# A change to a kernel

A Trainium2 kernel in raw Bass. Each change is traced through the code before it is run; then its result is given, and at the end why.

## The inputs

From the reference program:

~~~python
kernel_name = 'mk_macaron_d1_jaxref_r8_b9f0d4'
~~~

The reference program's inputs, by name, type and shape:

~~~text
L0_attn_x: float32 [4, 512, 128]
L0_attn_Wq: float32 [128, 128]
L0_attn_Wv: float32 [128, 128]
L0_attn_Wo: float32 [128, 128]
L0_attn_Wg: float32 [128, 128]
L0_attn_beta: float32 [16]
L0_attn_ln_gamma: float32 [128]
L0_attn_ln_beta: float32 [128]
L0_ffn_w_router: float32 [128, 8]
L0_ffn_w1: float32 [8, 128, 512]
L0_ffn_b1: float32 [8, 512]
L0_ffn_w2: float32 [8, 512, 128]
L0_ffn_b2: float32 [8, 128]
~~~

## The kernel

This version passes the check below. Lines that stand in the diff are not repeated here, as marked.

~~~python
from contextlib import ExitStack
import concourse.bass as bass
from concourse import mybir
ALU = mybir.AluOpType
ACT = mybir.ActivationFunctionType
AX_X = mybir.AxisListType.X
F32 = mybir.dt.float32
F16 = mybir.dt.float16
I32 = mybir.dt.int32
P = 128
H = 128
T = 2048
NT = T // P
SEQ = 512
NG = T // SEQ
TG = SEQ // P
E = 8
F = 512
FC = F // P
NJ = NT + E - 1
# ... lines 21 to 28 stand in the diff
    with ExitStack() as ctx:
        def sb(name, shape, dt=F32):
            return ctx.enter_context(nc.sbuf_tensor(name, shape, dt))
        def bank(name):
            return ctx.enter_context(nc.psum_tensor(name, [P, 512], F32))
        def sem(name):
# ... lines 35 to 44 stand in the diff
        XN = sb("XN", [P, NT, H])
        XNT = sb("XNT", [P, NG, SEQ])
        W1 = sb("W1", [P, E, W1C])
        W2 = sb("W2", [P, E, FC * H])
        B2 = sb("B2", [P, E, H])
        AW = sb("AW", [P, A_END])
        CST = sb("CST", [P, C_END])
        ident = CST[:, C_ID:C_ID + P]
        bns = sb("bns", [P, TG, 6])
        mv = sb("mv", [P, NT, 2])
# ... lines 55 to 95 stand in the diff
        decay_t = sb("decay_t", [P, 1])
        decay = sb("decay", [P, 1])
        decay_row = sb("decay_row", [P, SEQ])
        gb_half = sb("gb_half", [P, 2])
        state = sb("state", [P, 2, SEQ])
        yq = sb("yq", [P, 2, SEQ])
        th = sb("th", [P, 2, SEQ])
        gate2 = sb("gate2", [P, 2, SEQ])
        sq = sb("sq", [P, 2, SEQ])
        dg = sb("dg", [P, 2, SEQ])
        bg = sb("bg", [P, 2, SEQ])
        vary = sb("vary", [P, 2, TG])
        rstd_y = sb("rstd_y", [P, 2, TG])
        psT = [bank("psT0"), bank("psT1")]
        psH = [bank("psH0"), bank("psH1")]
        psY = [bank("psY0"), bank("psY1")]
        psR = bank("psR")
        psX = bank("psX")
        psV, psQ, psG, psD = psH[0], psH[1], psY[0], psY[1]
        x_in = sems("x_in", NG)
        w1_in, w2_in, b2_in, aw_in, cst_in = sem("w1_in"), sem("w2_in"), sem("b2_in"), sem("aw_in"), sem("cst_in")
        order = sem("order")
        nh_set = sem("nh_set")
        var_sb, rstd_sb, xn_sb = sems("var_sb", 3), sems("rstd_sb", 3), sems("xn_sb", 3)
        xt_ps, xt_sb = sems("xt_ps", 3), sems("xt_sb", 3)
# ... lines 121 to 126 stand in the diff
        xg_ps, xg_sb, w1_sb, h_ps = sems("xg_ps", 2), sems("xg_sb", 2), sems("w1_sb", 2), sems("h_ps", 2)
        h_sb, y_ps, y_sb = sems("h_sb", 2), sems("y_ps", 2), sems("y_sb", 2)
        dt_sb, decay_sb = sem("dt_sb"), sem("decay_sb")
        v_ps, q_ps, g_ps, scan_sb, yq_sb = sem("v_ps"), sem("q_ps"), sem("g_ps"), sem("scan_sb"), sem("yq_sb")
        d_ps, th_sb, gate_sb, sq_sb, dg_sb, bg_sb = (sem("d_ps"), sem("th_sb"), sem("gate_sb"), sem("sq_sb"),
                                                     sem("dg_sb"), sem("bg_sb"))
        vy_ps, o_ps, vy_sb, ry_sb, x2_sb = sem("vy_ps"), sem("o_ps"), sem("vy_sb"), sem("ry_sb"), sem("x2_sb")
        fin_sb, done = sem("fin_sb"), sem("done")
        def ring_count(j, r):
            return (j - r) * (16 // RING) + 16
        def ring_total(r):
            return 16 * len(range(r, NJ, RING))
        block = ctx.enter_context(nc.Block())
        @block.sync
        def _(sp):
            for g in range(NG):
                sp.dma_start(X[:, g * TG:(g + 1) * TG, :], x_rows[:, g * TG:(g + 1) * TG, :]).then_inc(x_in[g], 16)
                if g == 0:
                    sp.dma_start(CST[:, :], const).then_inc(cst_in, 16)
                    sp.dma_start(AW[:, :], attn).then_inc(aw_in, 16)
# ... lines 147 to 166 stand in the diff
            sp.wait_ge(done, 16 * NG)
        @block.gpsimd
        def _(pool):
            nc.gpsimd.memset(neg_half[:, :], -0.5).then_inc(nh_set, 1)
            pool.wait_ge(nh_set, 1)
# ... lines 172 to 215 stand in the diff
                act.wait_ge(xt_ps[n], g + 1)
                nc.scalar.copy(XNT[:, g, :], psT[g % 2][:, :]).then_inc(xt_sb[n], 1)
# ... lines 218 to 235 stand in the diff
            def square(b):
                act.wait_ge(d_ps, b + 1)
                nc.scalar.activation(sq[:, b % 2, :], psD[:, :], ACT.Square).then_inc(sq_sb, 1)
            def beta_gate(b):
                act.wait_ge(gate_sb, b + 1)
                nc.scalar.activation(bg[:, b % 2, :], gate2[:, b % 2, :], ACT.Copy,
                                     scale=gb_half[:, 1:2]).then_inc(bg_sb, 1)
            act.wait_ge(aw_in, 16)
            nc.scalar.activation(decay_t[:, :], AW[:, A_DECAY:A_DECAY + 1], ACT.Tanh, scale=0.5).then_inc(dt_sb, 1)
            for g in range(NG):
                evacuate(0, g)
# ... lines 247 to 282 stand in the diff
                pe.wait_ge(cnt_sb[k], 1)
# ... lines 284 to 289 stand in the diff
                                            start=(t == 0), stop=(t == NT - 1))
                last.then_inc(row_ps[k], 1)
# ... lines 292 to 302 stand in the diff
                    pe.wait_ge(y_sb[k], j - 1)
                e = pe.value_load(expert_of_tile[0:1, bass.ds(j, 1)], min_val=0, max_val=E - 1)
                for c in range(FC):
                    pe.wait_ge(h_sb[k], j * FC + (c + 1))
                    last = nc.tensor.matmul(psY[u][:, 0:H], hid[:, u, c * P:(c + 1) * P],
                                            W2[:, bass.ds(e, 1), c * H:(c + 1) * H].rearrange("p e n -> p (e n)"),
                                            start=(c == 0), stop=(c == FC - 1))
                last.then_inc(y_ps[k], 1)
            def ffn(k):
                pe.wait_ge(exp_sb[k], 1)
                turn(k, 0, 0)
                turn(k, 1, 1)
# ... lines 315 to 321 stand in the diff
                end = (NJ - 2) - (NJ - 2) % RING
                with pe.Fori(1, end // RING) as q:
                    for r in range(RING):
# ... lines 325 to 331 stand in the diff
                pe.wait_ge(xt_sb[1], b + 1)
                for bank_, col, sem_, free in ((psV, A_V, v_ps, scan_sb), (psQ, A_Q, q_ps, yq_sb),
                                               (psG, A_G, g_ps, gate_sb)):
                    if b:
                        pe.wait_ge(free, b)
                    nc.tensor.matmul(bank_[:, :], AW[:, col:col + H], XNT[:, b, :],
                                     start=True, stop=True).then_inc(sem_, 1)
            def centre(b):
                pe.wait_ge(yq_sb, b + 1)
                if b:
                    pe.wait_ge(dg_sb, b)
                nc.tensor.matmul(psD[:, :], CST[:, C_CENTER:C_CENTER + P], yq[:, b % 2, :],
# ... lines 344 to 349 stand in the diff
                last.then_inc(vy_ps, 1)
                if b:
                    pe.wait_ge(x2_sb, b)
                pe.wait_ge(dg_sb, b + 1)
                for i in range(TG):
                    nc.tensor.matmul(psR[:, i * P:(i + 1) * P], dg[:, b % 2, i * P:(i + 1) * P],
                                     AW[:, A_O:A_O + H], start=True, stop=True)
                pe.wait_ge(bg_sb, b + 1)
                for i in range(TG):
                    last = nc.tensor.matmul(psX[:, i * P:(i + 1) * P], bg[:, b % 2, i * P:(i + 1) * P],
                                            AW[:, A_O:A_O + H], start=True, stop=True)
# ... lines 361 to 392 stand in the diff
        def _(dve):
            steps = [0]
            def step(ins):
                steps[0] += 1
                ins.then_inc(order, 1)
                dve.wait_ge(order, steps[0])
            def over(ap, n):
                return ap.unsqueeze(2).broadcast_to([ap.shape[0], ap.shape[1], n])
            def rows(ap, n):
                return ap.unsqueeze(1).broadcast_to([ap.shape[0], n, ap.shape[1]])
            v = nc.vector
            def ln_stats(n, g):
                for i in range(TG):
                    last = v.bn_stats(bns[:, i, :], X[:, g * TG + i, :])
                step(last)
# ... lines 408 to 413 stand in the diff
                dve.wait_ge(rstd_sb[n], g + 1)
                for t in range(g * TG, (g + 1) * TG):
# ... lines 416 to 476 stand in the diff
                    dve.wait_ge(y_out[k][r], ring_count(j, r) - 16)
                dve.wait_ge(y_ps[k], j + 1)
                v.tensor_tensor(ys[:, r, :], psY[r % 2][:, 0:H],
# ... lines 480 to 504 stand in the diff
                return last
            def ffn_then_stats(b):
                step(add_ffn(0, b))
                ln_stats(1, b)
            def attend(b):
                u = b % 2
                dve.wait_ge(v_ps, b + 1)
                v.tensor_tensor_scan(state[:, u, :], decay_row[:, :], psV[:, :], 0.0,
                                     ALU.mult, ALU.add).then_inc(scan_sb, 1)
                dve.wait_ge(scan_sb, b + 1)
                dve.wait_ge(q_ps, b + 1)
                v.tensor_tensor(yq[:, u, :], psQ[:, :], state[:, u, :], ALU.mult).then_inc(yq_sb, 1)
                dve.wait_ge(th_sb, b + 1)
                v.scalar_tensor_tensor(gate2[:, u, :], th[:, u, :], 1.0, psG[:, :], ALU.add,
                                       ALU.mult).then_inc(gate_sb, 1)
                dve.wait_ge(gate_sb, b + 1)
                dve.wait_ge(d_ps, b + 1)
                dve.wait_ge(sq_sb, b + 1)
                v.scalar_tensor_tensor(dg[:, u, :], psD[:, :], gb_half[:, 0:1], gate2[:, u, :], ALU.mult,
                                       ALU.mult).then_inc(dg_sb, 1)
            def var_y(b):
                dve.wait_ge(vy_ps, b + 1)
                v.tensor_scalar(vary[:, b % 2, :], psT[b % 2][:, 0:TG], 1.0 / H, EPS, ALU.mult,
                                ALU.add).then_inc(vy_sb, 1)
            def add_attention(b):
                dve.wait_ge(o_ps, b + 1)
                dve.wait_ge(ry_sb, b + 1)
                for i in range(TG):
                    t = b * TG + i
                    last = v.scalar_tensor_tensor(X[:, t, :], psR[:, i * P:(i + 1) * P], rstd_y[:, b % 2, i:i + 1],
                                                  X[:, t, :], ALU.mult, ALU.add)
                step(last)
                chunk = X[:, b * TG:(b + 1) * TG, :].rearrange("p t h -> p (t h)")
# ... lines 538 to 556 stand in the diff
            ffn(0)
# ... lines 558 to 585 stand in the diff
                add_ffn(1, g).then_inc(fin_sb, 1)
def kernel(**inputs):
    import numpy as np
    import concourse.bacc as bacc
    from concourse.bass_utils import run_bass_kernel_spmd
    a = {n: np.asarray(v) for n, v in inputs.items()}
    w1 = a["L0_ffn_w1"].transpose(1, 0, 2)
    b1 = a["L0_ffn_b1"].reshape(E, FC, P).transpose(2, 0, 1)
    w2 = a["L0_ffn_w2"].reshape(E, FC, P, H).transpose(2, 0, 1, 3)
    attn = np.concatenate([a["L0_attn_Wq"].T, a["L0_attn_Wv"].T, a["L0_attn_Wg"].T, a["L0_attn_Wo"].T,
                           a["L0_attn_ln_gamma"][:, None], a["L0_attn_ln_beta"][:, None],
                           np.repeat(a["L0_attn_beta"], H // a["L0_attn_beta"].shape[0])[:, None],
                           a["L0_ffn_w_router"]], axis=1)
    const = np.zeros((P, C_END), np.float32)
    const[:, C_ID:C_ID + P] = np.eye(P)
    const[:, C_TRI:C_TRI + P] = np.triu(np.ones((P, P)), 1)
    const[:, C_ONE:C_ONE + P] = 1.0
    const[:, C_CENTER:C_CENTER + P] = np.eye(P) - 1.0 / H
# ... lines 604 to 610 stand in the diff
        "w2": np.ascontiguousarray(w2.reshape(P, E * F)),
        "b2": np.ascontiguousarray(a["L0_ffn_b2"].reshape(E * H)),
        "attn": np.ascontiguousarray(attn),
        "const": const,
    }
    nc = bacc.Bacc("TRN2", target_bir_lowering=False, num_devices=1)
    args = [nc.dram_tensor(n, v.shape, mybir.dt.from_np(v.dtype), kind="ExternalInput").ap()
            for n, v in arrays.items()]
    out = nc.dram_tensor("out", (T, H), F32, kind="ExternalOutput").ap()
    program(nc, *args, out)
    r = run_bass_kernel_spmd(nc, [arrays], core_ids=[0])
    return r.results[0]["out"].reshape(a["L0_attn_x"].shape)
~~~

## The check

Each version is built for the chip and then run in the instruction-level simulator with its race detector on. The run must end, and the outputs must be finite and agree with the reference within bounds. A version can fail by a data race, a semaphore race, a deadlock, NaN or inf, wrong values, a read of memory that it has not written, or a refusal by the build. The simulator fills memory that was never written with NaN and refuses most reads of bytes that still belong to an earlier tile.

## Change 1, to the kernel above

~~~diff
--- before.py
+++ after.py
@@ -21,8 +21,10 @@
 RING = 4
 W1C = F + FC
 EPS = 1e-5
+ROUND = 1.5 * 2.0 ** 23
 C_ID, C_TRI, C_ONE, C_CENTER, C_IOTA, C_DEC, C_MASK, C_TOK = 0, 128, 256, 384, 512, 640, 648, 776
-C_END = C_TOK + NT
+C_LANE = C_TOK + NT
+C_END = C_LANE + 1
 A_Q, A_V, A_G, A_O, A_GAMMA, A_BETA, A_DECAY, A_ROUTER = 0, 128, 256, 384, 512, 513, 514, 515
 A_END = A_ROUTER + E
 def program(nc, x, w1, w2, b2, attn, const, out):
@@ -35,10 +37,10 @@
             return ctx.enter_context(nc.semaphore(name))
         def sems(name, n):
             return [sem(f"{name}{i}") for i in range(n)]
-        xn_dram = nc.dram_tensor("xn_rows", [T, H], F32, kind="Internal").ap()
-        y_dram = nc.dram_tensor("y_slots", [NJ * P, H], F32, kind="Internal").ap()
-        xn_rows = xn_dram.rearrange("(p t) h -> p t h", t=NT)
-        y_rows = y_dram.rearrange("(j p) h -> p j h", p=P)
+        xn_dram = nc.dram_tensor("xn_rows", [T + P, H], F32, kind="Internal").ap()
+        y_dram = nc.dram_tensor("y_rows", [T, H], F32, kind="Internal").ap()
+        xn_rows = xn_dram[0:T, :].rearrange("(p t) h -> p t h", t=NT)
+        y_rows = y_dram.rearrange("(p t) h -> p t h", t=NT)
         x_rows = x.rearrange("(t p) h -> p t h", p=P)
         out_rows = out.rearrange("(t p) h -> p t h", p=P)
         X = sb("X", [P, NT, H])
@@ -55,41 +57,41 @@
         vare = sb("vare", [P, NT])
         rstd = sb("rstd", [P, NT])
         neg_half = sb("neg_half", [P, TG])
+        nmr = sb("nmr", [P, NT])
+        nmean = sb("nmean", [P, NT])
+        iota16 = sb("iota16", [P, P], F16)
+        tok_i = sb("tok_i", [P, NT], I32)
+        logits = sb("logits", [P, NT, E])
         rmax = sb("rmax", [P, NT])
         z = sb("z", [P, NT, E])
         ez = sb("ez", [P, NT, E])
         ssum = sb("ssum", [P, NT])
-        rsum = sb("rsum", [P, NT])
-        prob = sb("prob", [P, NT, E])
-        pmax = sb("pmax", [P, NT])
+        prob = sb("prob", [P, NT])
         half_w = sb("half_w", [P, NT])
         key = sb("key", [P, NT, E])
         kmax = sb("kmax", [P, NT])
         oh = sb("oh", [P, E, NT])
         cnt = sb("cnt", [P, E])
         run = sb("run", [P, E, NT])
-        tot_i = sb("tot_i", [P, E], I32)
-        tiles_i = sb("tiles_i", [P, E], I32)
-        tiles_f = sb("tiles_f", [P, E])
-        end_t = sb("end_t", [P, E])
-        base_t = sb("base_t", [P, E])
-        base_s = sb("base_s", [P, E])
+        part = sb("part", [P, 2 * E, NT])
+        tiles_r = sb("tiles_r", [P, E])
+        tiles = sb("tiles", [P, 1 + E])
+        ends = sb("ends", [P, 1 + E])
+        base = sb("base", [P, E])
         slot_f = sb("slot_f", [P, NT])
         slot_i = sb("slot_i", [P, NT], I32)
         lane_i = sb("lane_i", [P, NT], I32)
         tile_i = sb("tile_i", [P, NT], I32)
-        lane_f = sb("lane_f", [P, NT])
-        tile_f = sb("tile_f", [P, NT])
         lane_oh = sb("lane_oh", [P, NT, P], F16)
-        tile_oh = sb("tile_oh", [P, NT, NJ])
         tile_tok = sb("tile_tok", [P, NT, NJ], F16)
+        unused = sb("unused", [P, NJ])
         row_of_slot = sb("row_of_slot", [P, NJ], I32)
         past = sb("past", [P, NJ, E])
         exp_f = sb("exp_f", [P, NJ])
         expert_of_tile = sb("expert_of_tile", [P, NJ], I32)
         xg = sb("xg", [P, RING, H])
-        xgt = sb("xgt", [P, 2, P])
-        w1c = sb("w1c", [P, 2, W1C])
+        xgt = sb("xgt", [P, RING, P])
+        w1c = sb("w1c", [P, RING, W1C])
         hid = sb("hid", [P, 2, F])
         ys = sb("ys", [P, RING, H])
         yt = sb("yt", [P, NT, H])
@@ -121,6 +123,8 @@
         logit_ps, z_sb, ez_sb, cnt_sb = sems("logit_ps", 2), sems("z_sb", 2), sems("ez_sb", 2), sems("cnt_sb", 2)
         pref_ps, hot_sb, row_ps, row_sb = sems("pref_ps", 2), sems("hot_sb", 2), sems("row_ps", 2), sems("row_sb", 2)
         exp_sb, xn_out = sems("exp_sb", 2), sems("xn_out", 2)
+        logit_sb, slot_sb, tile_sb = sems("logit_sb", 2), sems("slot_sb", 2), sems("tile_sb", 2)
+        pow_sb, spare_out, tok_sb = sem("pow_sb"), sem("spare_out"), sem("tok_sb")
         xg_in = [sems(f"xg_in{k}_", RING) for k in range(2)]
         y_out = [sems(f"y_out{k}_", RING) for k in range(2)]
         yt_in = [sems(f"yt_in{k}_", NG) for k in range(2)]
@@ -147,20 +151,18 @@
             sp.dma_start(W1[:, :, :].rearrange("p e n -> p (e n)"), w1).then_inc(w1_in, 16)
             sp.dma_start(W2[:, :, :].rearrange("p e n -> p (e n)"), w2).then_inc(w2_in, 16)
             sp.dma_start(B2[:, :, :].rearrange("p e n -> p (e n)"), b2.partition_broadcast(P)).then_inc(b2_in, 16)
+            sp.wait_ge(cst_in, 16)
+            sp.dma_start(xn_dram[T:T + P, :], ident).then_inc(spare_out, 16)
             for k in range(2):
                 for g in range(NG):
                     sp.wait_ge(xn_sb[2 * k], g + 1)
                     sp.dma_start(xn_rows[:, g * TG:(g + 1) * TG, :],
                                  XN[:, g * TG:(g + 1) * TG, :]).then_inc(xn_out[k], 16)
-                def store(j, r):
-                    sp.wait_ge(y_sb[k], j + 1)
-                    sp.dma_start(y_rows[:, bass.ds(j, 1), :].rearrange("p j h -> p (j h)"),
-                                 ys[:, r, :]).then_inc(y_out[k][r], 16)
-                with sp.Fori(0, NJ // RING) as q:
-                    for r in range(RING):
-                        store(q * RING + r, r)
-                for j in range(NJ - NJ % RING, NJ):
-                    store(j, j % RING)
+                for r in range(RING):
+                    sp.wait_ge(y_out[k][r], ring_total(r))
+                for g in range(NG):
+                    sp.dma_start(yt[:, g * TG:(g + 1) * TG, :],
+                                 y_rows[:, g * TG:(g + 1) * TG, :]).then_inc(yt_in[k][g], 16)
             for g in range(NG):
                 sp.wait_ge(fin_sb, g + 1)
                 sp.dma_start(out_rows[:, g * TG:(g + 1) * TG, :], X[:, g * TG:(g + 1) * TG, :]).then_inc(done, 16)
@@ -172,44 +174,49 @@
             def rsqrt_x(n, g):
                 c = slice(g * TG, (g + 1) * TG)
                 pool.wait_ge(var_sb[n], g + 1)
-                nc.gpsimd.tensor_tensor(rstd[:, c], vare[:, c], neg_half[:, :], ALU.pow).then_inc(rstd_sb[n], 1)
+                nc.gpsimd.tensor_tensor(rstd[:, c], vare[:, c], neg_half[:, :], ALU.pow).then_inc(pow_sb, 1)
+                pool.wait_ge(pow_sb, n * NG + g + 1)
+                nc.gpsimd.tensor_tensor(nmr[:, c], nmean[:, c], rstd[:, c], ALU.mult).then_inc(rstd_sb[n], 1)
             def rsqrt_y(b):
                 pool.wait_ge(vy_sb, b + 1)
                 nc.gpsimd.tensor_tensor(rstd_y[:, b % 2, :], vary[:, b % 2, :], neg_half[:, :],
                                         ALU.pow).then_inc(ry_sb, 1)
-            def gather_slots(k):
+            def tile_hots(k):
+                pool.wait_ge(slot_sb[k], 1)
+                for t in range(NT):
+                    last = nc.gpsimd.tensor_scalar(tile_tok[:, t, :], iota16[:, 0:NJ], tile_i[:, t:t + 1],
+                                                   tok_i[:, t:t + 1], ALU.is_equal, ALU.mult)
+                last.then_inc(tile_sb[k], 1)
+            def ffn(k):
                 pool.wait_ge(row_sb[k], 1)
                 pool.wait_ge(xn_out[k], 16 * NG)
-                for j in range(NJ):
+                def gather(j):
                     if j >= RING:
                         pool.wait_ge(xg_ps[k], j - RING + 1)
                     pool.indirect_dma_start(out=xg[:, j % RING, :], out_offset=None, in_=xn_dram,
                                             in_offset=bass.IndirectOffsetOnAxis(ap=row_of_slot[:, j:j + 1], axis=0)
                                             ).then_inc(xg_in[k][j % RING], 16)
-            def all_stored(k):
-                for r in range(RING):
-                    pool.wait_ge(y_out[k][r], ring_total(r))
-            def gather_tokens(k, g):
-                for t in range(g * TG, (g + 1) * TG):
-                    pool.indirect_dma_start(out=yt[:, t, :], out_offset=None, in_=y_dram,
-                                            in_offset=bass.IndirectOffsetOnAxis(ap=slot_i[:, t:t + 1], axis=0)
-                                            ).then_inc(yt_in[k][g], 16)
+                for j in range(RING):
+                    gather(j)
+                for j in range(NJ):
+                    pool.wait_ge(y_sb[k], j + 1)
+                    pool.indirect_dma_start(out=y_dram, in_=ys[:, j % RING, :], in_offset=None,
+                                            out_offset=bass.IndirectOffsetOnAxis(ap=row_of_slot[:, j:j + 1], axis=0),
+                                            bounds_check=T - 1, oob_is_err=False).then_inc(y_out[k][j % RING], 16)
+                    if j + RING < NJ:
+                        gather(j + RING)
             for g in range(NG):
                 rsqrt_x(0, g)
-            gather_slots(0)
-            all_stored(0)
-            gather_tokens(0, 0)
-            for g in range(1, NG):
-                gather_tokens(0, g)
-                rsqrt_x(1, g - 1)
-            rsqrt_x(1, NG - 1)
+            tile_hots(0)
+            pool.wait_ge(spare_out, 16)
+            ffn(0)
+            for g in range(NG):
+                rsqrt_x(1, g)
             for b in range(NG):
                 rsqrt_y(b)
                 rsqrt_x(2, b)
-            gather_slots(1)
-            all_stored(1)
-            for g in range(NG):
-                gather_tokens(1, g)
+            tile_hots(1)
+            ffn(1)
         @block.scalar
         def _(act):
             def evacuate(n, g):
@@ -218,18 +225,25 @@
             def softmax_exp(k):
                 act.wait_ge(z_sb[k], 1)
                 nc.scalar.activation(ez[:, :, :], z[:, :, :], ACT.Exp).then_inc(ez_sb[k], 1)
-            def hidden(k, j, u):
+            def normalise(n, g):
+                act.wait_ge(rstd_sb[n], g + 1)
+                for t in range(g * TG, (g + 1) * TG):
+                    last = nc.scalar.activation(XN[:, t, :], X[:, t, :], ACT.Identity, scale=rstd[:, t:t + 1],
+                                                bias=nmr[:, t:t + 1])
+                last.then_inc(xn_sb[n], 1)
+            def hidden(k, j, r):
+                u = r % 2
                 act.wait_ge(h_ps[k], j + 1)
                 act.wait_ge(w1_sb[k], j + 1)
                 for c in range(FC):
                     nc.scalar.activation(hid[:, u, c * P:(c + 1) * P], psH[u][:, c * P:(c + 1) * P], ACT.Relu,
-                                         bias=w1c[:, u, F + c:F + c + 1]).then_inc(h_sb[k], 1)
+                                         bias=w1c[:, r, F + c:F + c + 1]).then_inc(h_sb[k], 1)
             def ffn(k):
-                with act.Fori(0, NJ // 2) as q:
-                    for u in range(2):
-                        hidden(k, q * 2 + u, u)
-                for j in range(NJ - NJ % 2, NJ):
-                    hidden(k, j, j % 2)
+                with act.Fori(0, NJ // RING) as q:
+                    for r in range(RING):
+                        hidden(k, q * RING + r, r)
+                for j in range(NJ - NJ % RING, NJ):
+                    hidden(k, j, j % RING)
             def tanh_gate(b):
                 act.wait_ge(g_ps, b + 1)
                 nc.scalar.activation(th[:, b % 2, :], psG[:, :], ACT.Tanh, scale=0.5).then_inc(th_sb, 1)
@@ -247,36 +261,49 @@
             softmax_exp(0)
             ffn(0)
             act.wait_ge(decay_sb, 1)
+            normalise(1, 0)
             evacuate(1, 0)
+            normalise(1, 1)
             tanh_gate(0)
             evacuate(1, 1)
-            for b in range(NG):
-                square(b)
-                beta_gate(b)
-                if b + 1 < NG:
-                    tanh_gate(b + 1)
-                if b + 2 < NG:
-                    evacuate(1, b + 2)
-                if b == NG - 2:
-                    evacuate(2, 0)
-            for g in range(1, NG):
-                evacuate(2, g)
+            square(0)
+            beta_gate(0)
+            normalise(1, 2)
+            tanh_gate(1)
+            evacuate(1, 2)
+            normalise(1, 3)
+            square(1)
+            beta_gate(1)
+            tanh_gate(2)
+            evacuate(1, 3)
+            normalise(2, 0)
+            square(2)
+            beta_gate(2)
+            evacuate(2, 0)
+            tanh_gate(3)
+            normalise(2, 1)
+            square(3)
+            beta_gate(3)
+            evacuate(2, 1)
+            normalise(2, 2)
+            evacuate(2, 2)
+            normalise(2, 3)
+            evacuate(2, 3)
             softmax_exp(1)
             ffn(1)
         @block.tensor
         def _(pe):
-            def transpose_x(n, g):
+            def transpose_x(n, g, bank_read=None):
                 pe.wait_ge(xn_sb[n], g + 1)
-                if g >= 2:
-                    pe.wait_ge(xt_sb[n], g - 1)
+                if bank_read:
+                    pe.wait_ge(*bank_read)
                 for i in range(TG):
                     last = nc.tensor.transpose(psT[g % 2][:, i * P:(i + 1) * P], XN[:, g * TG + i, :], ident)
                 last.then_inc(xt_ps[n], 1)
             def route(k, g):
                 pe.wait_ge(xt_sb[2 * k], g + 1)
                 for i in range(TG):
-                    t = g * TG + i
-                    last = nc.tensor.matmul(psR[:, t * E:(t + 1) * E], XNT[:, g, i * P:(i + 1) * P],
+                    last = nc.tensor.matmul(psT[g % 2][:, i * E:(i + 1) * E], XNT[:, g, i * P:(i + 1) * P],
                                             AW[:, A_ROUTER:A_ROUTER + E], start=True, stop=True)
                 last.then_inc(logit_ps[k], 1)
             def slot_table(k):
@@ -284,6 +311,7 @@
                 nc.tensor.matmul(psX[:, 0:E], CST[:, C_TRI:C_TRI + P], cnt[:, :], start=True, stop=True)
                 nc.tensor.matmul(psX[:, E:2 * E], CST[:, C_ONE:C_ONE + P], cnt[:, :],
                                  start=True, stop=True).then_inc(pref_ps[k], 1)
+                pe.wait_ge(tile_sb[k], 1)
                 pe.wait_ge(hot_sb[k], 1)
                 for t in range(NT):
                     last = nc.tensor.matmul(psX[:, 2 * E:2 * E + NJ], lane_oh[:, t, :], tile_tok[:, t, :],
@@ -292,11 +320,13 @@
             def turn(k, j, r):
                 pe.wait_ge(xg_in[k][r], ring_count(j, r))
                 nc.tensor.transpose(psT[r % 2][:, 0:P], xg[:, r, :], ident).then_inc(xg_ps[k], 1)
-            def up(k, j, u):
+            def up(k, j, r):
+                u = r % 2
+                pe.wait_ge(w1_sb[k], j + 1)
                 pe.wait_ge(xg_sb[k], j + 1)
                 for c in range(FC):
-                    last = nc.tensor.matmul(psH[u][:, c * P:(c + 1) * P], w1c[:, u, c * P:(c + 1) * P],
-                                            xgt[:, u, :], start=True, stop=True)
+                    last = nc.tensor.matmul(psH[u][:, c * P:(c + 1) * P], w1c[:, r, c * P:(c + 1) * P],
+                                            xgt[:, r, :], start=True, stop=True)
                 last.then_inc(h_ps[k], 1)
             def down(k, j, u, reused):
                 if reused:
@@ -315,7 +345,7 @@
                 up(k, 0, 0)
                 def steady(s, r, reused):
                     turn(k, s + 2, (r + 2) % RING)
-                    up(k, s + 1, (r + 1) % 2)
+                    up(k, s + 1, (r + 1) % RING)
                     down(k, s, r % 2, reused)
                 for s in range(RING):
                     steady(s, s, s >= 2)
@@ -325,7 +355,7 @@
                         steady(q * RING + r, r, True)
                 for s in range(end, NJ - 2):
                     steady(s, s % RING, True)
-                up(k, NJ - 1, (NJ - 1) % 2)
+                up(k, NJ - 1, (NJ - 1) % RING)
                 down(k, NJ - 2, (NJ - 2) % 2, True)
                 down(k, NJ - 1, (NJ - 1) % 2, True)
             def project(b):
@@ -344,6 +374,8 @@
                                  start=True, stop=True).then_inc(d_ps, 1)
             def project_out(b):
                 pe.wait_ge(sq_sb, b + 1)
+                if b >= 2:
+                    pe.wait_ge(logit_sb[1], b - 1)
                 for i in range(TG):
                     last = nc.tensor.matmul(psT[b % 2][:, i:i + 1], sq[:, b % 2, i * P:(i + 1) * P],
                                             CST[:, C_ONE:C_ONE + 1], start=True, stop=True)
@@ -361,32 +393,39 @@
                 last.then_inc(o_ps, 1)
             pe.wait_ge(cst_in, 16)
             pe.wait_ge(aw_in, 16)
-            for g in range(NG):
-                transpose_x(0, g)
+            transpose_x(0, 0)
+            transpose_x(0, 1)
+            for g in range(NG):
                 route(0, g)
+                if g + 2 < NG:
+                    transpose_x(0, g + 2, (logit_sb[0], g + 1))
             slot_table(0)
             pe.wait_ge(w2_in, 16)
             ffn(0)
             transpose_x(1, 0)
             project(0)
             transpose_x(1, 1)
-            for b in range(NG):
-                centre(b)
-                if b + 1 < NG:
-                    project(b + 1)
-                project_out(b)
-                if b + 2 < NG:
-                    pe.wait_ge(vy_sb, b + 1)
-                    transpose_x(1, b + 2)
-                if b == NG - 2:
-                    pe.wait_ge(vy_sb, b + 1)
-                    transpose_x(2, 0)
-            pe.wait_ge(vy_sb, NG)
-            for g in range(1, NG):
-                transpose_x(2, g)
-            pe.wait_ge(x2_sb, NG)
-            for g in range(NG):
-                route(1, g)
+            centre(0)
+            project(1)
+            project_out(0)
+            transpose_x(1, 2, (vy_sb, 1))
+            centre(1)
+            project(2)
+            project_out(1)
+            transpose_x(1, 3, (vy_sb, 2))
+            centre(2)
+            transpose_x(2, 0)
+            project(3)
+            route(1, 0)
+            project_out(2)
+            centre(3)
+            transpose_x(2, 1)
+            route(1, 1)
+            project_out(3)
+            transpose_x(2, 2, (vy_sb, 3))
+            route(1, 2)
+            transpose_x(2, 3, (vy_sb, 4))
+            route(1, 3)
             slot_table(1)
             ffn(1)
         @block.vector
@@ -408,6 +447,7 @@
                 for i in range(TG):
                     last = v.bn_aggr(mv[:, g * TG + i, :], bns[:, i, :])
                 step(last)
+                v.tensor_scalar(nmean[:, g * TG:(g + 1) * TG], mv[:, g * TG:(g + 1) * TG, 0], -1.0, None, ALU.mult)
                 v.tensor_scalar(vare[:, g * TG:(g + 1) * TG], mv[:, g * TG:(g + 1) * TG, 1], EPS, None,
                                 ALU.add).then_inc(var_sb[n], 1)
             def ln_apply(n, g):
@@ -416,61 +456,61 @@
                     last = v.tensor_scalar(XN[:, t, :], X[:, t, :], mv[:, t, 0:1], rstd[:, t:t + 1],
                                            ALU.subtract, ALU.mult)
                 last.then_inc(xn_sb[n], 1)
+            def keep_logits(k, g):
+                dve.wait_ge(logit_ps[k], g + 1)
+                v.tensor_copy(logits[:, g * TG:(g + 1) * TG, :].rearrange("p t e -> p (t e)"),
+                              psT[g % 2][:, 0:TG * E]).then_inc(logit_sb[k], 1)
             def routing(k):
-                dve.wait_ge(logit_ps[k], NG)
-                logits = psR[:, 0:NT * E].rearrange("p (t e) -> p t e", e=E)
-                step(v.tensor_reduce(rmax[:, :], logits, AX_X, ALU.max))
-                v.tensor_tensor(z[:, :, :], logits, over(rmax[:, :], E), ALU.subtract).then_inc(z_sb[k], 1)
-                dve.wait_ge(ez_sb[k], 1)
-                step(v.tensor_reduce(ssum[:, :], ez[:, :, :], AX_X, ALU.add))
-                step(v.reciprocal(rsum[:, :], ssum[:, :]))
-                step(v.tensor_tensor(prob[:, :, :], ez[:, :, :], over(rsum[:, :], E), ALU.mult))
-                step(v.tensor_reduce(pmax[:, :], prob[:, :, :], AX_X, ALU.max))
-                v.tensor_scalar(half_w[:, :], pmax[:, :], 0.5, None, ALU.mult)
-                step(v.tensor_tensor(key[:, :, :], prob[:, :, :], over(pmax[:, :], E), ALU.is_equal))
-                step(v.tensor_tensor(key[:, :, :], key[:, :, :], rows(CST[:, C_DEC:C_DEC + E], NT), ALU.mult))
+                dve.wait_ge(logit_sb[k], NG)
+                step(v.tensor_reduce(rmax[:, :], logits[:, :, :], AX_X, ALU.max))
+                v.tensor_tensor(z[:, :, :], logits[:, :, :], over(rmax[:, :], E), ALU.subtract).then_inc(z_sb[k], 1)
+                dve.wait_ge(z_sb[k], 1)
+                step(v.scalar_tensor_tensor(key[:, :, :], z[:, :, :], 0.0, rows(CST[:, C_DEC:C_DEC + E], NT),
+                                            ALU.is_equal, ALU.mult))
                 step(v.tensor_reduce(kmax[:, :], key[:, :, :], AX_X, ALU.max))
                 step(v.tensor_tensor(oh[:, :, :].rearrange("p e t -> p t e"), key[:, :, :], over(kmax[:, :], E),
                                      ALU.is_equal))
                 v.tensor_reduce(cnt[:, :], oh[:, :, :], AX_X, ALU.add).then_inc(cnt_sb[k], 1)
                 step(v.tensor_tensor_scan(run[:, :, :].rearrange("p e t -> p (e t)"), CST[:, C_MASK:C_MASK + NT * E],
                                           oh[:, :, :].rearrange("p e t -> p (e t)"), 0.0, ALU.mult, ALU.add))
+                v.tensor_tensor(part[:, 0:E, :], run[:, :, :], oh[:, :, :], ALU.mult)
                 dve.wait_ge(pref_ps[k], 1)
-                step(v.tensor_scalar(tot_i[:, :], psX[:, E:2 * E], float(P - 1), None, ALU.add))
-                step(v.tensor_scalar(tiles_i[:, :], tot_i[:, :], 7, None, ALU.logical_shift_right))
-                step(v.tensor_copy(tiles_f[:, :], tiles_i[:, :]))
-                step(v.tensor_tensor_scan(end_t[:, :], CST[:, C_ONE:C_ONE + E], tiles_f[:, :], 0.0,
+                step(v.tensor_scalar(tiles_r[:, :], psX[:, E:2 * E], 0.5 * P - 0.5, 1.0 / P, ALU.add, ALU.mult))
+                step(v.tensor_scalar(tiles[:, 1:1 + E], tiles_r[:, :], ROUND, ROUND, ALU.add, ALU.subtract))
+                step(v.tensor_tensor_scan(ends[:, :], CST[:, C_ONE:C_ONE + 1 + E], tiles[:, :], -1.0 / P,
                                           ALU.mult, ALU.add))
-                step(v.tensor_tensor(base_t[:, :], end_t[:, :], tiles_f[:, :], ALU.subtract))
-                step(v.scalar_tensor_tensor(base_s[:, :], base_t[:, :], float(P), psX[:, 0:E], ALU.mult, ALU.add))
-                step(v.tensor_tensor(run[:, :, :], run[:, :, :], over(base_s[:, :], NT), ALU.add))
-                step(v.tensor_tensor(run[:, :, :], run[:, :, :], oh[:, :, :], ALU.mult))
-                step(v.tensor_reduce(slot_f[:, :], run[:, :, :].rearrange("p e t -> p t e"), AX_X, ALU.add))
-                step(v.tensor_scalar(slot_i[:, :], slot_f[:, :], -1.0, None, ALU.add))
-                v.tensor_scalar(lane_i[:, :], slot_i[:, :], P - 1, None, ALU.bitwise_and)
-                step(v.tensor_scalar(tile_i[:, :], slot_i[:, :], 7, None, ALU.logical_shift_right))
-                v.tensor_copy(lane_f[:, :], lane_i[:, :])
-                step(v.tensor_copy(tile_f[:, :], tile_i[:, :]))
-                v.tensor_tensor(lane_oh[:, :, :], rows(CST[:, C_IOTA:C_IOTA + P], NT), over(lane_f[:, :], P),
-                                ALU.is_equal)
-                step(v.tensor_tensor(tile_oh[:, :, :], rows(CST[:, C_IOTA:C_IOTA + NJ], NT), over(tile_f[:, :], NJ),
-                                     ALU.is_equal))
-                v.tensor_tensor(tile_tok[:, :, :], tile_oh[:, :, :], over(CST[:, C_TOK:C_TOK + NT], NJ),
-                                ALU.mult).then_inc(hot_sb[k], 1)
-                step(v.tensor_tensor(past[:, :, :], rows(end_t[:, :], NJ), over(CST[:, C_IOTA:C_IOTA + NJ], E),
+                step(v.scalar_tensor_tensor(base[:, :], ends[:, 0:E], float(P), psX[:, 0:E], ALU.mult, ALU.add))
+                step(v.tensor_tensor(part[:, E:2 * E, :], oh[:, :, :], over(base[:, :], NT), ALU.mult))
+                step(v.tensor_reduce(slot_f[:, :], part[:, :, :].rearrange("p e t -> p t e"), AX_X, ALU.add))
+                step(v.tensor_copy(slot_i[:, :], slot_f[:, :]))
+                v.tensor_scalar(tile_i[:, :], slot_i[:, :], 7, None,
+                                ALU.logical_shift_right).then_inc(slot_sb[k], 1)
+                step(v.tensor_scalar(lane_i[:, :], slot_i[:, :], P - 1, None, ALU.bitwise_and))
+                for t in range(NT):
+                    last = v.tensor_scalar(lane_oh[:, t, :], iota16[:, :], lane_i[:, t:t + 1], None, ALU.is_equal)
+                last.then_inc(hot_sb[k], 1)
+                step(v.tensor_tensor(past[:, :, :], rows(ends[:, 1:1 + E], NJ), over(CST[:, C_IOTA:C_IOTA + NJ], E),
                                      ALU.is_le))
                 step(v.tensor_reduce(exp_f[:, :], past[:, :, :], AX_X, ALU.add))
                 v.tensor_scalar(expert_of_tile[:, :], exp_f[:, :], float(E - 1), None, ALU.min).then_inc(exp_sb[k], 1)
                 dve.wait_ge(row_ps[k], 1)
-                v.tensor_copy(row_of_slot[:, :], psX[:, 2 * E:2 * E + NJ]).then_inc(row_sb[k], 1)
+                step(v.tensor_scalar(unused[:, :], psX[:, 2 * E:2 * E + NJ], 0.0, CST[:, C_LANE:C_LANE + 1],
+                                     ALU.is_equal, ALU.mult))
+                v.scalar_tensor_tensor(row_of_slot[:, :], psX[:, 2 * E:2 * E + NJ], float(T), unused[:, :],
+                                       ALU.add, ALU.add).then_inc(row_sb[k], 1)
+                dve.wait_ge(ez_sb[k], 1)
+                step(v.tensor_reduce(ssum[:, :], ez[:, :, :], AX_X, ALU.add))
+                step(v.reciprocal(prob[:, :], ssum[:, :]))
+                step(v.tensor_scalar(half_w[:, :], prob[:, :], 0.5, None, ALU.mult))
             def expert(j):
                 return dve.value_load(expert_of_tile[0:1, bass.ds(j, 1)], min_val=0, max_val=E - 1)
-            def fetch(k, j, u):
+            def fetch_w1(k, j, r):
                 e = expert(j)
-                v.tensor_copy(w1c[:, u, :], W1[:, bass.ds(e, 1), :].rearrange("p e n -> p (e n)")
+                v.tensor_copy(w1c[:, r, :], W1[:, bass.ds(e, 1), :].rearrange("p e n -> p (e n)")
                               ).then_inc(w1_sb[k], 1)
+            def fetch_x(k, j, r):
                 dve.wait_ge(xg_ps[k], j + 1)
-                v.tensor_copy(xgt[:, u, :], psT[u][:, 0:P]).then_inc(xg_sb[k], 1)
+                v.tensor_copy(xgt[:, r, :], psT[r % 2][:, 0:P]).then_inc(xg_sb[k], 1)
             def finish(k, j, r, reused):
                 e = expert(j)
                 if reused:
@@ -480,25 +520,35 @@
                                 B2[:, bass.ds(e, 1), :].rearrange("p e n -> p (e n)"), ALU.add).then_inc(y_sb[k], 1)
             def ffn(k):
                 dve.wait_ge(exp_sb[k], 1)
-                fetch(k, 0, 0)
-                fetch(k, 1, 1)
+                for j in range(3):
+                    fetch_w1(k, j, j)
+                fetch_x(k, 0, 0)
+                fetch_x(k, 1, 1)
                 def steady(s, r, reused):
-                    dve.wait_ge(h_ps[k], s + 1)
-                    dve.wait_ge(h_sb[k], FC * s + FC)
-                    fetch(k, s + 2, r % 2)
+                    fetch_x(k, s + 2, (r + 2) % RING)
+                    if reused:
+                        dve.wait_ge(h_ps[k], s)
+                        dve.wait_ge(h_sb[k], FC * s)
+                    fetch_w1(k, s + 3, (r + 3) % RING)
                     finish(k, s, r, reused)
                 for s in range(RING):
+                    if s:
+                        dve.wait_ge(h_ps[k], s)
+                        dve.wait_ge(h_sb[k], FC * s)
                     steady(s, s, False)
-                end = (NJ - 2) - (NJ - 2) % RING
+                end = (NJ - 3) - (NJ - 3) % RING
                 with dve.Fori(1, end // RING) as q:
                     for r in range(RING):
                         steady(q * RING + r, r, True)
-                for s in range(end, NJ - 2):
-                    steady(s, s % RING, True)
-                for s in range(NJ - 2, NJ):
+                for s in range(end, NJ):
+                    if s + 3 < NJ:
+                        steady(s, s % RING, True)
+                        continue
+                    if s + 2 < NJ:
+                        fetch_x(k, s + 2, (s + 2) % RING)
                     finish(k, s, s % RING, True)
             def add_ffn(k, g):
-                dve.wait_ge(yt_in[k][g], 16 * TG)
+                dve.wait_ge(yt_in[k][g], 16)
                 for t in range(g * TG, (g + 1) * TG):
                     last = v.scalar_tensor_tensor(X[:, t, :], yt[:, t, :], half_w[:, t:t + 1], X[:, t, :],
                                                   ALU.mult, ALU.add)
@@ -538,19 +588,23 @@
                 v.tensor_tensor(chunk, chunk, psX[:, :], ALU.add).then_inc(x2_sb, 1)
                 dve.wait_ge(x2_sb, b + 1)
                 ln_stats(2, b)
-            dve.wait_ge(x_in[0], 16)
-            ln_stats(0, 0)
-            for g in range(1, NG):
+            v.memset(tiles[:, 0:1], 0.0)
+            for g in range(NG):
                 dve.wait_ge(x_in[g], 16)
                 ln_stats(0, g)
-                ln_apply(0, g - 1)
+                if g:
+                    ln_apply(0, g - 1)
             ln_apply(0, NG - 1)
+            dve.wait_ge(cst_in, 16)
+            v.tensor_copy(iota16[:, :], CST[:, C_IOTA:C_IOTA + P])
+            v.tensor_copy(tok_i[:, :], CST[:, C_TOK:C_TOK + NT])
             dve.wait_ge(dt_sb, 1)
             v.tensor_scalar(decay[:, :], decay_t[:, :], 0.5, 0.5, ALU.mult, ALU.add)
             v.memset(decay_row[:, :], 1.0)
             step(v.tensor_scalar(gb_half[:, :], AW[:, A_GAMMA:A_GAMMA + 2], 0.5, None, ALU.mult))
             v.tensor_scalar(decay_row[:, :], decay_row[:, :], decay[:, 0:1], None, ALU.mult).then_inc(decay_sb, 1)
-            dve.wait_ge(cst_in, 16)
+            for g in range(NG):
+                keep_logits(0, g)
             routing(0)
             dve.wait_ge(w1_in, 16)
             dve.wait_ge(b2_in, 16)
@@ -558,28 +612,24 @@
             dve.wait_ge(decay_sb, 1)
             ffn_then_stats(0)
             ffn_then_stats(1)
-            ln_apply(1, 0)
             ffn_then_stats(2)
-            ln_apply(1, 1)
             attend(0)
             ffn_then_stats(3)
-            ln_apply(1, 2)
             var_y(0)
             attend(1)
-            ln_apply(1, 3)
             add_attention(0)
             var_y(1)
             attend(2)
             add_attention(1)
-            ln_apply(2, 0)
+            keep_logits(1, 0)
             var_y(2)
             attend(3)
             add_attention(2)
+            keep_logits(1, 1)
             var_y(3)
-            ln_apply(2, 1)
             add_attention(3)
-            ln_apply(2, 2)
-            ln_apply(2, 3)
+            keep_logits(1, 2)
+            keep_logits(1, 3)
             routing(1)
             ffn(1)
             for g in range(NG):
@@ -604,7 +654,8 @@
     const[:, C_IOTA:C_IOTA + P] = np.arange(P)
     const[:, C_DEC:C_DEC + E] = E - np.arange(E)
     const[:, C_MASK:C_MASK + NT * E] = np.tile(np.arange(NT) > 0, E)
-    const[:, C_TOK:C_TOK + NT] = NT * np.arange(P)[:, None] + np.arange(NT)
+    const[:, C_TOK:C_TOK + NT] = NT * np.arange(P)[:, None] + np.arange(NT) - T
+    const[:, C_LANE] = np.arange(P)
     arrays = {
         "x": np.ascontiguousarray(a["L0_attn_x"].reshape(T, H)),
         "w1": np.ascontiguousarray(np.concatenate([w1, b1], axis=2).reshape(P, E * W1C)),
~~~

### Trace

1. Hunks in order.
- Constants: `ROUND`, `C_LANE`; `C_END` grows by one.
- DRAM: `xn_dram` gains P spare rows; `y_dram` becomes token-ordered [T, H].
- SBUF: adds `nmr`, `nmean`, `iota16`, `tok_i`, `logits`, `part`, `tiles`, `ends`, `unused`; `xgt` and `w1c` go from 2 slots to RING.
- Semaphores: `logit_sb`, `slot_sb`, `tile_sb`, `pow_sb`, `spare_out`, `tok_sb`.
- SP: stores the spare rows, no longer stores y, loads `yt` plainly.
- Pool: computes `nmr`, builds `tile_tok`, gathers and scatters.
- ACT: `normalise` for n=1,2, and a hand-written order.
- PE: `route` writes psT instead of psR; `up` uses slot r; new order.
- DVE: `keep_logits`, new `routing`, `fetch` split in two, ln_apply only for n=0.
- Host: token column minus T, lane column.

2. Routing numbers. `tiles_r` = (n+63.5)/128. n=0 gives 0.496 and rounds to 0, n=1 gives 0.504 and 1, n=128 gives 1.496 and 1, n=129 gives 1.504 and 2. At 1.5·2^23 the fp32 spacing is 1, so add and subtract give ceil(n/128). `ends[0]` = -1/128 and later entries are the cumulative tiles minus 1/128. `base` = 128·cum - 1 + prefix; with the inclusive `run`, the first slot is 0. `past` compares cum-1/128 <= j, true exactly for cum <= j. Column 0 of `tiles` comes from `v.memset(tiles[:, 0:1], 0.0)`, before many steps. The arithmetic holds.

3. Token table. `tok_i` runs from -2048 to -1, exact in F16. An empty slot sums to 0, so `unused` = lane and the row is 2048+lane; a used slot gives 0..2047. All 128 rows of a tile are distinct. Are the spare rows written before a gather? `sp.dma_start(xn_dram[T:T + P, :], ident)` and `pool.wait_ge(spare_out, 16)` say yes. The scatter drops rows above T-1; every token owns one slot, so `y_dram` is full before the load. The layout "(p t) h" matches NT*p+t.

4. Operands. `tile_hots` passes two I32 pointers, `tile_i` and `tok_i`, of one dtype. The Trainium skill's page on DVE scalar operands lets the Vector engine read such scalars at their own dtype and asks that two share one; for GpSimd it does not say. Values stay below 2^24. No Pool operand is in PSUM. `base` and `row_of_slot` each take one PSUM tensor. `iota16` and `tok_i` are written before the steps that precede `slot_sb`. Legality on Pool remains slightly open.

5. Softmax change. At the maximum z is exactly 0, and exp(0)=1, so the top probability is 1/ssum. `half_w` = 0.5/ssum agrees. DVE waits on `z_sb` before `key` and on `ez_sb` before `ssum`. ACT issues softmax_exp before its ffn, so no wait is circular.

6. `w1c` ring. Steady(s) writes slot (s+3)%4, last used by tile s-1. Its readers are PE up(s-1), which makes h_ps = s, and ACT bias reads, which make h_sb = FC*s. Both are waited. Trip s=0 writes fresh slot 3; s=1 waits 1 and 4 and writes slot 0; s=19 waits 19 and 76 and writes tile 22. End = 20-0 = 20, so Fori covers 4..19; s=20 does fetch_x(22), and 21 and 22 only finish. Counts reach 23.

7. `xgt` ring. fetch_x(s+2) overwrites tile s-2. In the first four trips, `h_ps >= s` precedes it; at s=2 that covers up(0). Later, the preceding trip waited h_ps >= s-1, exactly up(s-2). Turn(s+2) reuses psT[s%2] after up(s) waited xg_sb >= s+1. PE up now waits w1_sb itself. ACT writes hid for j after h_ps j+1, which follows down(j-2); the tensor engine page gives matmul completion in order.

8. Gather and scatter. Gathers 0..3 go first; gather(j+4) follows y_sb j+1 and needs xg_ps j+1. PE turn(s+2) needs gather s+2, issued after y_sb for tile s-2, so PE is never starved. `ys[r]` is reused after `y_out` reaches its ring count, and only one DMA at a time uses each ring semaphore. SP waits all ring totals: 96, 96, 96, 80.

9. Can two scatters in flight hit the same DRAM row? Tiles j and j+1 have no order between them. Used rows are unique tokens, and rows 2048 and above are dropped by `bounds_check=T - 1`. Actual addresses are disjoint. A detector that counted an indirect write as the whole of `y_dram` would object; the printed lines do not settle that.

10. Layer norm. pow_sb targets n*NG+g+1 follow Pool's order 1..12. `nmean` is written before the in-order `vare` increment. Rewriting it for n=2 follows o_ps, behind normalise(1,b), which saw rstd_sb. XN rewritten by ACT for n=1 follows the xn_out store: Pool waited xn_out before the FFN, then raised rstd_sb[1].

11. psT banks in the middle. T(1,2) waits vy_sb 1; T(1,3) waits vy_sb 2. T(2,0) has no bank wait: psT0 held T(1,2), and project(2) already waited xt_sb[1] >= 3. route(1,0) waits xt_sb[2] >= 1; project_out(2) waits logit_sb[1] >= 1. T(2,1): project(3) waited xt_sb[1] >= 4. project_out(3) waits logit_sb 2, T(2,2) vy_sb 3, T(2,3) vy_sb 4. In phase 0, T(0,g+2) waits logit_sb g+1. No collision appears.

12. Is there a cycle? attend(1) needs sq(1), behind E(1,2) and N(1,3); those need vy_sb 1 and ffn_then_stats(3), both earlier on DVE. attend(2) needs sq(2), behind N(2,0), which needs add_attention(0), earlier. E(2,0) needs T(2,0), after centre(2), satisfied by yq of attend(2). tanh(3) needs project(3), with gate_sb 3 available. attend(3) needs N(2,1), fed by add_attention(1), earlier. keep_logits(1,0) needs route(1,0), before project_out(2). keep_logits(1,1) follows attend(3), which feeds centre(3). The tail runs N, T, E, route in order. Nothing circular.

13. Double buffers. attend(2) rewrites gate2[0], read by ACT beta_gate(0): o_ps 1, after PE's bg_sb wait, was taken in add_attention(0). The sq, bg and th slots follow d_ps or g_ps in the same way.

14. Second phase. SP overwrites `xn_dram` only after all y_out[0], which imply all gathers. Scatters of k=1 follow DVE's yt_in[0] waits. psX is rewritten after cnt_sb[1], beyond x2 4.

15. Weighing: no certain fault was found. The riskiest new access is the concurrent scatter into `y_dram`, closed by unique rows and the bounds check; next are I32 pointer scalars on Pool. A pass is forecast.

Verdict before the run: it passes the check (chance of passing: 77 in 100).

### Result

The version passed the check.

## Why change 1 passed

A near version failed with a data race:

~~~text
RaceCondition: Single-core race (core 0)
WRITE(y_rows) without proper synchronization with prior op WRITE(y_rows) that updates y_out0_2 to 80, but this WRITE only waited on y_out0_2 >= 64. Both are SDMA packets (numbered per (queue, engine) ring, over the whole run, in the order their producers registered them): prior is packet #40 on SWDGE queue 0 (qPoolDynamic) engine 0; current is packet #42 on SWDGE queue 0 (qPoolDynamic) engine 0: same ring (engine 0), but no packet from #40 up to (not including) #42 carries DMB or WB, and a bit on the later packet itself orders nothing before it. Remedy: DMB or WB on the earlier packet (or one  [cut]
[cut]
~~~

From that version to this one:

~~~diff
--- before.py
+++ after.py
@@ -39,7 +39,7 @@
             return [sem(f"{name}{i}") for i in range(n)]
         xn_dram = nc.dram_tensor("xn_rows", [T + P, H], F32, kind="Internal").ap()
-        y_dram = nc.dram_tensor("y_rows", [T + P, H], F32, kind="Internal").ap()
+        y_dram = nc.dram_tensor("y_rows", [T, H], F32, kind="Internal").ap()
         xn_rows = xn_dram[0:T, :].rearrange("(p t) h -> p t h", t=NT)
-        y_rows = y_dram[0:T, :].rearrange("(p t) h -> p t h", t=NT)
+        y_rows = y_dram.rearrange("(p t) h -> p t h", t=NT)
         x_rows = x.rearrange("(t p) h -> p t h", p=P)
         out_rows = out.rearrange("(t p) h -> p t h", p=P)
@@ -202,6 +202,6 @@
                     pool.wait_ge(y_sb[k], j + 1)
                     pool.indirect_dma_start(out=y_dram, in_=ys[:, j % RING, :], in_offset=None,
-                                            out_offset=bass.IndirectOffsetOnAxis(ap=row_of_slot[:, j:j + 1], axis=0)
-                                            ).then_inc(y_out[k][j % RING], 16)
+                                            out_offset=bass.IndirectOffsetOnAxis(ap=row_of_slot[:, j:j + 1], axis=0),
+                                            bounds_check=T - 1, oob_is_err=False).then_inc(y_out[k][j % RING], 16)
                     if j + RING < NJ:
                         gather(j + RING)
~~~

The likeliest place to break is the scatter into `y_dram`. Pool issues tile j's scatter after `pool.wait_ge(y_sb[k], j + 1)`, and no wait orders it against the previous tile's scatter. Unused slots carry row 2048 + lane, so two tiles that both leave a lane unused name the same row.

The near version kept those rows (`[T + P, H]`, no bounds check). Its message reports WRITE against WRITE on `y_rows`. The prior write raises `y_out0_2` to 80, which is the fifth scatter of ring 2, tile 18. The later one has only `y_out0_2 >= 64`, the value that the visible `ring_count(j, r) - 16` gives for tile 18. It is likely tile 19, 20 or 21, since tile 22 would have waited for 80; the message names no tile.

Here `bounds_check=T - 1, oob_is_err=False` drops every row from 2048 up. What remains is one row per token, each written once per phase, so unordered scatters touch disjoint bytes. `y_dram` can then be `[T, H]`.

The rule, from the message and the Trainium skill's DMA page: the writes of two DMAs are not ordered by sharing a ring, so writes to the same bytes need a completion wait. The code makes the bytes differ instead.

The trace in hindsight. The forecast was right. Step 9 decided it: it asked whether two scatters in flight can hit one row and closed that with unique token rows and `bounds_check=T - 1`; step 3 supplied the row values. Recounted: tokens -2048 to -1, ring totals 96, 96, 96, 80, last `fetch_w1` at s=19, `pow_sb` 1 to 12. 

Step 9's doubt about a detector that counts an indirect write as the whole of `y_dram` is settled by the pass: this scatter is not reported. Step 4's doubt about I32 pointer scalars on Pool is settled for the build and simulator only; a chip was not run. Step 8's claim that `ys[r]` is reused after its ring count rests on the wait in `finish`, whose guard `if reused:` is the last line of its diff hunk.

To carry over. When unordered indirect scatters replace plain stores, list the rows of the unused slots as well as the used ones across all DMAs in flight. Rows shared between two of them must be dropped, made to differ, or separated by a completion wait.
